# A change to a kernel

A Trainium2 kernel in raw Bass. Each change is traced through the code before it is run; then its result is given, and at the end why.

## The inputs

From the reference program:

~~~python
kernel_name = 'mk_dlrm_tower_d1_rec_r8_d1bef4'
~~~

The reference program's inputs, by name, type and shape:

~~~text
dense_ctx: float32 [2048, 16]
ids: int32 [2048, 26]
tbl_0: float32 [1250, 32]
tbl_1: float32 [1250, 32]
tbl_2: float32 [125000, 32]
tbl_3: float32 [125000, 32]
tbl_4: float32 [1000, 32]
tbl_5: float32 [1250, 32]
tbl_6: float32 [1250, 32]
tbl_7: float32 [1000, 32]
tbl_8: float32 [1250, 32]
tbl_9: float32 [1000, 32]
tbl_10: float32 [1250, 32]
tbl_11: float32 [12500, 32]
tbl_12: float32 [1250, 32]
tbl_13: float32 [12500, 32]
tbl_14: float32 [1250, 32]
tbl_15: float32 [125000, 32]
tbl_16: float32 [1250, 32]
tbl_17: float32 [1250, 32]
tbl_18: float32 [1250, 32]
tbl_19: float32 [1000, 32]
tbl_20: float32 [125000, 32]
tbl_21: float32 [12500, 32]
tbl_22: float32 [125000, 32]
tbl_23: float32 [12500, 32]
tbl_24: float32 [1000, 32]
tbl_25: float32 [1250, 32]
W_top1: float32 [272, 512]
b_top1: float32 [512]
W_top2: float32 [512, 256]
b_top2: float32 [256]
W_top3: float32 [256, 1]
L0_rec_W1: float32 [128, 26, 26]
L0_rec_b1: float32 [128]
L0_rec_W2: float32 [128, 128, 26]
L0_rec_b2: float32 [128]
~~~

## The kernel

This version passes the check below. Parts that the changes do not touch are left out, as marked.

~~~python
from contextlib import ExitStack
import concourse.bass as bass
from concourse import mybir
fp32 = mybir.dt.float32
int32 = mybir.dt.int32
bf16 = mybir.dt.bfloat16
fp32r = mybir.dt.float32r
ALU = mybir.AluOpType
ACT = mybir.ActivationFunctionType
NP = 128
B, F, K = 2048, 26, 32
H = 128
ND = 16
N1, N2 = 512, 256
TILES = B // NP
Q = NP // K
GROUPS = NP // Q
HALF = GROUPS // 2
UNIT = 4
UNITS = GROUPS // UNIT
BANK = 512
HF = F // 2
def tri(r):
    return r * (r + 1) // 2
NPAIR = tri(HF)
CONST = NPAIR
FIELD0 = 96
ROWS = FIELD0 + HF
ONE = F
TS = F + 1
LOW = 64
UPPER = CONST + 1 - LOW
SMALL = 7
TALL = 10
P28, N28 = 0, HF - 1
NU_LAST, MU_SMALL, MU_TALL = 0, 1, 1 + SMALL
P1, N1S = P28 + N28, 4
CROSS = [(0, 4), (4, 7), (7, 10), (10, 13)]
ONE_UPPER = [(1, 3), (2, 3)]
NPACK = P1 + N1S
KP = 96 + UPPER
V_ONE, V_P1 = 0, 1
V_OTHER = V_P1 + N1S
V_OWN = V_OTHER + HF
V_P28 = V_OWN + HF - SMALL
NV = V_P28 + N28
PARTS = 3
SHORTS = 3
def short_fields(rows):
    return sorted(sorted(range(F), key=lambda f: rows[f])[:SHORTS])
def build(nc, dense_ctx, ids, short_ids, tables, W_top1, b_top1, W_top2, b_top2, W_top3, W1, b1, W2, b2, out):
    ctx = ExitStack()
    with ctx:
        def sb(name, shape, dt=fp32):
            return ctx.enter_context(nc.sbuf_tensor(name, shape, dt))
        def sem(name):
            return ctx.enter_context(nc.semaphore(name))
        SHORT = short_fields([table.shape[0] for table in tables])
        SHORT_ROWS = tables[SHORT[0]].shape[0]
        assert all(tables[f].shape[0] == SHORT_ROWS for f in SHORT)
        CHUNK = max(n for n in range(1, NP + 1) if SHORT_ROWS % n == 0)
        CHUNKS = SHORT_ROWS // CHUNK
        idx = [sb(f"idx{n}", [NP, F], int32) for n in range(2)]
        emb = [sb(f"emb{n}", [NP, F * K]) for n in range(2)]
        embT = [sb(f"embT{n}", [NP, F * GROUPS]) for n in range(2)]
        diag = sb("diag", [NP, 2, GROUPS, Q, F + 1])
        PAIRS_SIZE, PACK_SIZE = 2 * HALF * 2 * ROWS, 2 * NPACK * NP
        work = sb("work", [NP, PAIRS_SIZE + PACK_SIZE])
        pairs = work[:, 0:PAIRS_SIZE].rearrange("p (n g c x) -> p n g c x", n=2, g=HALF, c=2)
        packs = work[:, PAIRS_SIZE:PAIRS_SIZE + PACK_SIZE].rearrange("p (n s b) -> p n s b", n=2, s=NPACK)
        t_area = sb("t_area", [NP, 2 * 2 * TS * NP])
        tsum = t_area[:, :].rearrange("p (n s b) -> p n s b", n=2, s=2 * TS)
        v = sb("v", [NP, NV, H])
        ident = sb("ident", [NP, NP])
        top1 = sb("top1", [NP, 2, N1])
        top1d = sb("top1d", [3 * K, N1 + N2], fp32r)
        top2_hi, top2_lo = (sb(f"top2_{part}", [NP, N1 // NP, N2], fp32r) for part in ("hi", "lo"))
        top3 = sb("top3", [NP, N2])
        b2k = sb("b2k", [NP, 1])
        denseT = sb("denseT", [3 * K, B], fp32r)
        z = sb("z", [NP, 2, NP])
        h1_hi, h1_lo = (sb(f"h1_{part}", [NP, N1], fp32r) for part in ("hi", "lo"))
        y = sb("y", [NP, TILES])
        yT = sb("yT", [TILES, NP])[:, :]
        zero = sb("zero", [NP, 1])
# ... lines 86 to 92 left out
        T_SIZE = 2 * TS * NP
        cut = [0, 0]
        def part_of_tsum(n, size):
            cut[n] += size
            assert cut[n] <= T_SIZE
            return t_area[:, n * T_SIZE + cut[n] - size:n * T_SIZE + cut[n]]
        w2raw = part_of_tsum(0, H * F).rearrange("p (i m) -> p i m", m=F)
        w1raw = part_of_tsum(0, F * F).rearrange("p (r c) -> p r c", c=F)
        w2T = part_of_tsum(1, F * H).rearrange("p (m h) -> p m h", h=H)
        w1p = part_of_tsum(1, 2 * (NPAIR + 1)).rearrange("p (c x) -> p c x", c=2)
        w1s = [part_of_tsum(1, F * HF).rearrange("p (y z) -> p y z", y=F) for c in range(2)]
        extra0 = sb("extra0", [NP, F, NPAIR])
        raw_tables, raw_left = (extra0[0:CHUNK, :, :].rearrange("p y x -> p (y x)")[:, n * SHORTS * CHUNKS * K:(n + 1) * SHORTS * CHUNKS * K]
                                .rearrange("p (j c k) -> p j c k", j=SHORTS, c=CHUNKS) for n in range(2))
        extra = [extra0[:, :, :], part_of_tsum(1, F * NPAIR).rearrange("p (y x) -> p y x", y=F)]
# ... lines 108 to 113 left out
        dense_hiT, dense_loT = (packs[:, 1, s:s + TILES * K // NP, :].rearrange("p s (t c) -> p (s t) c", c=K)
                                for s in (8, 12))
        psum = ctx.enter_context(nc.psum_tensor("psum", [NP, 8, BANK], fp32))
        z_ps, h1_ps, h2_ps, rows_ps = (psum[:, n, :] for n in range(4, 8))
        w1_in, w2_in, b1_in, b2_in = sem("w1_in"), sem("w2_in"), sem("b1_in"), sem("b2_in")
        dense_in, top_in = sem("dense_in"), sem("top_in")
        idx_in = [sem(f"idx_in{n}") for n in range(2)]
# ... lines 121 to 128 left out
        zero_ready, diag_zero = sem("zero_ready"), sem("diag_zero")
        dense_pad = sem("dense_pad")
        dense_ready = sem("dense_ready")
        dve_own = sem("dve_own")
        sym_ready = sem("sym_ready")
        prep_full = sem("prep_full")
        prep_out = sem("prep_out")
        extra_ready = sem("extra_ready")
        consts_ready = sem("consts_ready")
        embT_ready, diag_ready = sem("embT_ready"), sem("diag_ready")
        pairs_ready = sem("pairs_ready")
        pieces_out, packs_ready = sem("pieces_out"), sem("packs_ready")
        t_full, t_out = sem("t_full"), sem("t_out")
        z_full, z_out = sem("z_full"), sem("z_out")
        h1_full, h1_out = sem("h1_full"), sem("h1_out")
        top2_in, top2_ready = sem("top2_in"), sem("top2_ready")
        h1_lo_ready = sem("h1_lo_ready")
        h2_full, y_ready = sem("h2_full"), sem("y_ready")
        yT_full, yT_ready = sem("yT_full"), sem("yT_ready")
        stored = sem("stored")
        def rows_in(i, n, c):
            short = sum(f // HF == c for f in SHORT)
            return 16 * (HF - short) * (i + 1) + (16 * short if n == 0 else 0)
# ... lines 152 to 155 left out
        for j, (lo, hi) in enumerate(CROSS):
# ... lines 157 to 176 left out
        AFTER_MOVED = AFTER_W2T + F
        AFTER_V0 = AFTER_MOVED + (JOBS_W1 + len(v_jobs)) // 2
        PREPS = AFTER_MOVED + len(v_jobs)
        def prep_bank(n):
            return psum[:, 4 + n % 4, :]
        block = ctx.enter_context(nc.Block())
        @block.sync
        def _(eng):
            def load_idx(t, n):
                eng.dma_start(idx[n][:, :], ids[bass.ts(t, NP), :]).then_inc(idx_in[n], 16)
            def load_ids_all(t):
                src = short_ids[:, bass.ts(t, NP)].rearrange("(o j) b -> o j b", o=1)
                eng.dma_start(ids_all[:, :, :], src.broadcast_to([CHUNK, SHORTS, NP])).then_inc(ids_in, 16)
            load_idx(0, 0)
            load_idx(1, 1)
            eng.dma_start(w2raw.rearrange("p i m -> p (i m)"), W2.rearrange("h i m -> h (i m)")).then_inc(w2_in, 16)
            eng.dma_start(w1raw.rearrange("p r c -> p (r c)"), W1.rearrange("h r c -> h (r c)")).then_inc(w1_in, 16)
            for j in range(SHORTS):
                eng.dma_start(raw_tables[:, j].rearrange("p c k -> p (c k)"),
                              tables[SHORT[j]].rearrange("(p c) k -> p (c k)", c=CHUNKS)).then_inc(short_in, 16)
            load_ids_all(1)
            for c in range(2):
                eng.dma_start(w1p[:, c, NPAIR:NPAIR + 1], b1.rearrange("(h o) -> h o", o=1)).then_inc(b1_in, 16)
            eng.dma_start(b2k[:, :], b2.rearrange("(h o) -> h o", o=1)).then_inc(b2_in, 16)
            eng.wait_ge(dense_pad, 1)
            eng.dma_start(dense[:, :, 0:ND], dense_ctx.rearrange("(t p) c -> p t c", p=NP)).then_inc(dense_in, 16)
            eng.dma_start(top1[:, :, :], W_top1[0:2 * H, :].rearrange("(a p) n -> p a n", p=NP)).then_inc(top_in, 16)
            for at in (0, K, 2 * K):
                eng.dma_start(top_raw[at:at + ND, 0:N1], W_top1[2 * H:2 * H + ND, :]).then_inc(top_in, 16)
                eng.dma_start(top_raw[at + ND:at + ND + 1, N1:N1 + N2], b_top2.rearrange("(o n) -> o n", o=1)).then_inc(top_in, 16)
                eng.dma_start(top_raw[at + ND:at + ND + 1, 0:N1], b_top1.rearrange("(o n) -> o n", o=1)).then_inc(top_in, 16)
            eng.dma_start(top3[:, :], W_top3.rearrange("n o -> o n").broadcast_to([NP, N2])).then_inc(top_in, 16)
            eng.dma_start(top2_raw, W_top2.rearrange("(a p) n -> p a n", p=NP)).then_inc(top2_in, 16)
            def next_ids(i, n):
                t = 2 * i + n
                eng.wait_ge(embT_ready, 2 * t - 2)
                load_idx(t, n)
                load_ids_all(t)
            with eng.Fori(1, TILES // 2) as i:
                for n in range(2):
                    next_ids(i, n)
            eng.wait_ge(yT_ready, 1)
            eng.dma_start(out.rearrange("(t p) o -> t (p o)", p=NP), yT).then_inc(stored, 16)
            eng.wait_ge(stored, 16)
        LOADS_TOP = 11
        @block.gpsimd
        def _(eng):
            eng.memset(ident[:, :], 0.0).then_inc(ident_zero, 1)
            eng.wait_ge(ident_zero, 1)
            eng.affine_select(out=ident[:, :], in_=ident[:, :], compare_op=ALU.not_equal, fill=1.0, base=0,
                              pattern=[[-1, NP]], channel_multiplier=1).then_inc(ident_ready, 1)
            eng.iota(first_row_int[:, :], pattern=[[0, 1]], base=0, channel_multiplier=CHUNKS).then_inc(rows_known, 1)
            def gather(i, n):
                eng.wait_ge(idx_in[n], 16 * i + 16)
                eng.nop(nofuse=True)
                for f in range(F):
                    if f in SHORT and not (isinstance(i, int) and 2 * i + n == 0):
                        continue
                    eng.indirect_dma_start(
                        emb[n][:, f * K:(f + 1) * K], None, tables[f],
                        bass.IndirectOffsetOnAxis(ap=idx[n][:, f:f + 1], axis=0),
                    ).then_inc(gathered[n][f // HF], 16)
            gather(0, 0)
            gather(0, 1)
            with eng.Fori(1, TILES // 2) as i:
                for n in range(2):
                    eng.wait_ge(embT_ready, 2 * (2 * i + n - 1))
                    gather(i, n)
        @block.vector
        def _(eng):
# ... lines 247 to 253 left out
            own += 1
            eng.wait_ge(dve_own, own)
            w1t = w1raw.rearrange("p r c -> p c r")
            for c in range(2):
# ... lines 258 to 266 left out
            last.then_inc(sym_ready, 1)
            eng.wait_ge(diag_zero, 1)
            for q in range(Q):
                part = slice(K * q, K * q + K)
                nc.vector.memset(diag[part, :, :, q, ONE], 1.0)
            eng.wait_ge(dense_in, 16)
            nc.vector.tensor_copy(dense_hi.bitcast(fp32r), dense).then_inc(dve_own, 1)
            own += 1
            eng.wait_ge(dve_own, own)
            nc.vector.tensor_tensor(dense_lo, dense, dense_hi, ALU.subtract)
            nc.vector.transpose(dense_hiT.rearrange("p t c -> p (t c)"), dense_hi.rearrange("p t c -> p (t c)"))\
                .then_inc(dve_own, 1)
            own += 1
            eng.wait_ge(dve_own, own)
            nc.vector.transpose(dense_loT.rearrange("p t c -> p (t c)"), dense_lo.rearrange("p t c -> p (t c)"))\
                .then_inc(dve_own, 1)
            own += 1
            eng.wait_ge(dve_own, own)
            eng.wait_ge(top_in, 16 * LOADS_TOP)
            nc.vector.tensor_copy(top1d[:, :], top_raw[:, :]).then_inc(dve_own, 1)
            own += 1
            eng.wait_ge(dve_own, own)
            nc.vector.tensor_tensor(top1d[K:2 * K, :], top_raw[K:2 * K, :], top1d[K:2 * K, :].bitcast(fp32), ALU.subtract)
            nc.vector.memset(v[:, V_P1:V_P1 + N1S, :], 0.0)
# ... lines 291 to 314 left out
            def make_rows(t, n):
                eng.wait_ge(rows_full, t)
                for j, f in enumerate(SHORT):
                    last = nc.vector.tensor_reduce(
                        emb[n][:, f * K:f * K + K],
                        rows_ps[:, j * PARTS * K:(j + 1) * PARTS * K].rearrange("p (a k) -> p k a", a=PARTS),
                        mybir.AxisListType.X, ALU.add)
                last.then_inc(rows_ready, 1)
            make_onehot(1)
            for c in range(2):
                eng.wait_ge(prep_out, AFTER_W2T + HF * (c + 1))
                for x in range(HF):
                    halves = moved[:, c, x, x:F, x]
                    last = nc.vector.tensor_scalar(halves, halves, 0.5, None, ALU.mult)
                last.then_inc(dve_own, 1)
                own += 1
                eng.wait_ge(dve_own, own)
                by_x = moved[:, c].rearrange("p x y z -> p y z x")
                for r in range(HF):
# ... lines 334 to 340 left out
            eng.wait_ge(extra_ready, 2)
            nc.vector.memset(pairs[:, :, :, 0, CONST:FIELD0], 1.0)
            nc.vector.memset(pairs[:, :, :, 1, CONST:ROWS], 1.0)
            own_top2, own_zeros = own + 1, own + 2
            def split_top2():
                eng.wait_ge(top2_in, 16)
                nc.vector.tensor_copy(top2_hi[:, :, :], top2_raw).then_inc(dve_own, 1)
                eng.wait_ge(dve_own, own_top2)
                nc.vector.tensor_tensor(top2_lo[:, :, :], top2_raw, top2_hi[:, :, :].bitcast(fp32), ALU.subtract)\
                    .then_inc(top2_ready, 1)
            def zero_packs(n):
                nc.vector.memset(packs[:, n, :, :], 0.0).then_inc(dve_own, 1)
                eng.wait_ge(dve_own, own_zeros + n)
            def lay_out_dense(at, src):
                dst = denseT[at:at + K, :].rearrange("p (t q g) -> p q t g", q=Q, g=GROUPS)
                for q in range(Q):
                    last = nc.vector.tensor_copy(dst[:, q], src[K * q:K * q + K, :, :])
                last.then_inc(dense_ready, 1)
            def pack(t, n):
                if not (isinstance(t, int) and t < 2):
                    eng.wait_ge(z_full, t - 1)
                eng.wait_ge(t_out, UNITS * t + UNITS)
                for c in range(2):
                    first, second = 32 * 2 * c, 32 * (2 * c + 1)
                    own_at, other_at = c * TS + c * HF, c * TS + (1 - c) * HF
                    upper = slice(LOW, LOW + UPPER)
                    nc.vector.tensor_copy(packs[first:first + UPPER, n, P28:P28 + N28, :],
                                          tsum[upper, n, other_at:other_at + N28, :])
                    nc.vector.tensor_copy(packs[second:second + UPPER, n, P28 + NU_LAST, :],
                                          tsum[upper, n, other_at + N28, :])
                    nc.vector.tensor_copy(packs[second:second + tri(SMALL), n, P28 + MU_SMALL:P28 + MU_SMALL + SMALL, :],
                                          tsum[0:tri(SMALL), n, own_at:own_at + SMALL, :])
                    nc.vector.tensor_copy(packs[second:second + UPPER, n, P28 + MU_TALL:P28 + MU_TALL + HF - TALL, :],
                                          tsum[upper, n, own_at + TALL:own_at + HF, :])
                    quadrant, slot = ONE_UPPER[c]
                    nc.vector.tensor_copy(packs[32 * quadrant:32 * quadrant + UPPER, n, P1 + slot, :],
                                          tsum[upper, n, c * TS + ONE, :])
                for j, (lo, hi) in enumerate(CROSS):
                    last = nc.vector.tensor_copy(packs[32 * j:32 * j + HF, n, P1:P1 + hi - lo, :],
                                                 tsum[FIELD0:ROWS, n, HF + lo:HF + hi, :])
                last.then_inc(pieces_out, 1)
                eng.wait_ge(pieces_out, t + 1)
                for dst, src, count in ((HF, TS, HF), (SMALL, TS + HF + SMALL, HF - SMALL), (ONE, TS + ONE, 1)):
                    last = nc.vector.tensor_copy(tsum[LOW:2 * LOW, n, dst:dst + count, :],
                                                 tsum[0:LOW, n, src:src + count, :])
                last.then_inc(packs_ready, 1)
            def h1_low(t):
                eng.wait_ge(h1_out, t + 1)
                nc.vector.scalar_tensor_tensor(h1_lo[:, :], h1_ps, 0.0, h1_hi[:, :].bitcast(fp32), ALU.max,
                                               ALU.subtract).then_inc(h1_lo_ready, 1)
            def make_y(t):
                eng.wait_ge(h2_full, t + 1)
                nc.vector.scalar_tensor_tensor(h2_ps[:, 0:N2], h2_ps[:, 0:N2], 0.0, top3[:, :], ALU.max, ALU.mult,
                                               accum_out=y[:, bass.ds(t, 1)]).then_inc(y_ready, 1)
            def tile(t, i, n):
                if not (isinstance(t, int) and t < 1):
                    eng.wait_ge(rows_ready, t)
                e = embT[n][:, :].rearrange("p (m g) -> p g m", g=GROUPS)
                for c in range(2):
                    eng.wait_ge(gathered[n][c], rows_in(i, n, c))
                    if c == 0 and not (isinstance(t, int) and t < 2):
                        eng.wait_ge(diag_ready, t - 1)
                    nc.vector.transpose(embT[n][:, c * HF * K:(c + 1) * HF * K], emb[n][:, c * HF * K:(c + 1) * HF * K])\
                        .then_inc(embT_ready, 1)
                eng.wait_ge(embT_ready, 2 * t + 2)
                for half in range(2):
                    if not (isinstance(t, int) and t < 1):
                        eng.wait_ge(t_full, UNITS * t - UNITS + (UNITS // 2) * (half + 1))
                    g = slice(HALF * half, HALF * half + HALF)
                    for c in range(2):
                        for r in range(HF):
                            f = HF * c + r
                            last = nc.vector.tensor_tensor(pairs[:, half, :, c, tri(r):tri(r) + r + 1], e[:, g, HF * c:f + 1],
                                                           e[:, g, f:f + 1].broadcast_to([NP, HALF, r + 1]), ALU.mult)
                        if c == 0:
                            nc.vector.tensor_copy(pairs[:, half, :, 0, FIELD0:ROWS], e[:, g, 0:HF])
                        else:
                            last.then_inc(pairs_ready, 1)
                known = isinstance(t, int)
                if known and t == 0:
                    split_top2()
                    zero_packs(0)
                    for at, src in ((0, dense_hiT), (K, dense_hiT), (2 * K, dense_loT)):
                        lay_out_dense(at, src)
                if not known or t >= 3:
                    make_y(t - 3)
                if not known or t >= 1:
                    pack(t - 1, 1 - n)
                if known and t == 1:
                    eng.wait_ge(top2_ready, 1)
                    eng.wait_ge(dense_ready, 3)
                    zero_packs(1)
                if not known or t >= 2:
                    h1_low(t - 2)
                if not isinstance(t, int) or t + 1 < TILES:
                    make_rows(t + 1, 1 - n)
                if not isinstance(t, int) or t + 2 < TILES:
                    make_onehot(t + 2)
# ... lines 439 to 442 left out
                    tile(2 * i + n, i, n)
            for t in range(TILES - 2, TILES):
                tile(t, t // 2, t % 2)
            pack(TILES - 1, 1)
            make_y(TILES - 3)
            h1_low(TILES - 2)
            make_y(TILES - 2)
            h1_low(TILES - 1)
            make_y(TILES - 1)
            eng.wait_ge(yT_full, 1)
            nc.vector.tensor_copy(yT, h1_ps[0:TILES, 0:NP]).then_inc(yT_ready, 1)
        @block.scalar
        def _(eng):
            eng.wait_ge(zero_ready, 1)
            nc.scalar.copy(diag[:, :, :, :, :].rearrange("p n g q m -> p (n g q m)"),
                           zero[:, :].broadcast_to([NP, 2 * GROUPS * Q * (F + 1)])).then_inc(diag_zero, 1)
            for n, ms in enumerate(w2T_jobs):
                eng.wait_ge(prep_full, n + 1)
                nc.scalar.copy(w2T[:, ms[0]:ms[-1] + 1, :].rearrange("p m h -> p (m h)"),
                               prep_bank(n)[:, 0:len(ms) * H]).then_inc(prep_out, 1)
            for x in range(F):
                n = AFTER_W2T + x
                eng.wait_ge(prep_full, n + 1)
                nc.scalar.copy(moved[:, x // HF, x % HF, x % HF:F, :].rearrange("p y z -> p (y z)"),
                               prep_bank(n)[:, 0:(F - x % HF) * HF]).then_inc(prep_out, 1)
            def v_out(lo, hi):
                for n in range(lo, hi):
                    eng.wait_ge(prep_full, n + 1)
                    for a, count, row, end, at, s in v_jobs[n - AFTER_MOVED][1]:
                        last = nc.scalar.copy(v[at:at + end - row, s:s + count, :],
                                              prep_bank(n)[row:end, a * H:(a + count) * H].rearrange("p (s h) -> p s h", h=H))
                    last.then_inc(prep_out, 1)
            def fill_diag(t, n, quadrants=range(Q)):
                eng.wait_ge(embT_ready, 2 * t + 2)
                if not (isinstance(t, int) and t < 2):
                    eng.wait_ge(t_full, UNITS * t - UNITS)
                for q in quadrants:
                    part = slice(K * q, K * q + K)
                    last = nc.scalar.copy(diag[part, n, :, q, 0:F],
                                          embT[n][part, :].rearrange("p (m g) -> p g m", g=GROUPS))
                if Q - 1 in quadrants:
                    last.then_inc(diag_ready, 1)
            def unit_out(t, n, u):
                if u == 0 and not (isinstance(t, int) and t < 2):
                    eng.wait_ge(z_full, t - 1)
                    eng.wait_ge(packs_ready, t - 1)
                eng.wait_ge(t_full, UNITS * t + u + 1)
                src = psum[0:ROWS, 2 * (u % 2):2 * (u % 2) + 2, :].rearrange("p a (b c) -> p (a b) c", b=2)
                src = src[:, :, 0:Q * 2 * TS].rearrange("p g (q s) -> p g q s", q=Q)
                dst = tsum[0:ROWS, n].rearrange("p s (q g) -> p g q s", q=Q)[:, UNIT * u:UNIT * u + UNIT]
                nc.scalar.copy(dst, src).then_inc(t_out, 1)
            def z_move(t):
                if not (isinstance(t, int) and t < 1):
                    eng.wait_ge(h1_full, t)
                eng.wait_ge(z_full, t + 1)
                nc.scalar.copy(z[:, 0, :], z_ps[:, 0:NP])
                nc.scalar.activation(z[:, 1, :], z_ps[:, NP:2 * NP], ACT.Identity, bias=b2k[:, 0:1]).then_inc(z_out, 1)
            def h1_move(t):
                if not (isinstance(t, int) and t < 1):
                    eng.wait_ge(h2_full, t)
                eng.wait_ge(h1_full, t + 1)
                nc.scalar.activation(h1_hi[:, :], h1_ps, ACT.Relu).then_inc(h1_out, 1)
            def step(t, n):
                known = isinstance(t, int)
                if not known or t < TILES:
                    for u in range(UNITS // 2):
                        unit_out(t, n, u)
                if not known or t >= 2:
                    h1_move(t - 2)
                if not known or t < TILES:
                    for u in range(UNITS // 2, UNITS):
                        unit_out(t, n, u)
                        if known and t == 0:
                            fill_diag(1, 1, [u - UNITS // 2])
                if not known or 0 < t < TILES - 1:
                    fill_diag(t + 1, 1 - n)
                if not known or 1 <= t <= TILES:
                    z_move(t - 1)
            eng.wait_ge(consts_ready, 1)
            v_out(AFTER_MOVED, AFTER_V0)
            fill_diag(0, 0)
            v_out(AFTER_V0, PREPS)
            for t in range(4):
                step(t, t % 2)
            with eng.Fori(2, TILES // 2 - 1) as i:
                for n in range(2):
                    step(2 * i + n, n)
            for t in range(TILES - 2, TILES + 2):
                step(t, t % 2)
        @block.tensor
        def _(eng):
            def free_bank(n):
                if n >= 4:
                    eng.wait_ge(prep_out, n - 3)
            eng.wait_ge(ident_ready, 1)
            eng.wait_ge(w2_in, 16)
# ... lines 539 to 544 left out
            for x in range(F):
                n = AFTER_W2T + x
                eng.wait_ge(prep_out, max(n - 3, x // 4 + 1))
                nc.tensor.matmul(prep_bank(n)[:, 0:(F - x % HF) * HF], w2T[:, x, :],
                                 w1s[x // HF][:, x % HF:F, :].rearrange("p y z -> p (y z)"),
# ... lines 550 to 572 left out
            def t_units(t, n, half):
                eng.wait_ge(pairs_ready, 2 * t + half + 1)
                if half == 0:
                    eng.wait_ge(diag_ready, t + 1)
                for u in range(half * UNITS // 2, (half + 1) * UNITS // 2):
                    if u == 1 and (not isinstance(t, int) or t + 1 < TILES):
                        short_rows(t + 1)
                    if not (isinstance(t, int) and UNITS * t + u < 2):
                        eng.wait_ge(t_out, UNITS * t + u - 1)
                    for j in range(UNIT):
                        g = UNIT * u + j
                        at = (j % 2) * (BANK // 2)
                        dst = psum[0:ROWS, 2 * (u % 2) + j // 2, at:at + Q * 2 * TS]
                        dst = dst.rearrange("p (q s) -> p q s", q=Q)
                        for c in range(2):
                            last = nc.tensor.matmul(dst[:, :, c * TS:(c + 1) * TS], pairs[:, half, g % HALF, c, :],
                                                    diag[:, n, g, :, :], start=True, stop=True)
                    last.then_inc(t_full, 1)
            def cin(t, n):
                eng.wait_ge(packs_ready, t + 1)
                if isinstance(t, int) and t == 0:
                    eng.wait_ge(prep_out, PREPS)
                else:
                    eng.wait_ge(z_out, t)
                terms = [(V_ONE, tsum, ONE, 2 * LOW)] + [(V_P1 + a, packs, P1 + a, KP) for a in range(N1S)]
                for a, (s, src, slot, rows) in enumerate(terms):
                    nc.tensor.matmul(z_ps[:, 0:NP], v[0:rows, s, :], src[0:rows, n, slot, :],
                                     start=(a == 0), stop=(a == len(terms) - 1))
                terms = [(V_OTHER + nu, tsum, HF + nu, 2 * LOW) for nu in range(HF)]
                terms += [(V_OWN + mu - SMALL, tsum, mu, 2 * LOW) for mu in range(SMALL, HF)]
                terms += [(V_P28 + a, packs, P28 + a, KP) for a in range(N28)]
                for a, (s, src, slot, rows) in enumerate(terms):
                    last = nc.tensor.matmul(z_ps[:, NP:2 * NP], v[0:rows, s, :], src[0:rows, n, slot, :],
                                            start=(a == 0), stop=(a == len(terms) - 1))
                last.then_inc(z_full, 1)
            def short_rows(t):
                eng.wait_ge(onehot_ready, t)
                if isinstance(t, int) and t == 1:
                    eng.wait_ge(prep_out, PREPS)
                else:
                    eng.wait_ge(rows_ready, t - 1)
                for j in range(SHORTS):
                    for c in range(CHUNKS):
                        last = nc.tensor.matmul(rows_ps[:, j * PARTS * K:(j + 1) * PARTS * K], onehot[:, c, j, :],
                                                table_parts[:, j, c].rearrange("p a k -> p (a k)"),
                                                start=(c == 0), stop=(c == CHUNKS - 1))
                last.then_inc(rows_full, 1)
            def layer1(t):
                if isinstance(t, int) and t == 0:
                    eng.wait_ge(dense_ready, 3)
                eng.wait_ge(z_out, t + 1)
                if not (isinstance(t, int) and t < 1):
                    eng.wait_ge(h1_lo_ready, t)
                for a in range(N1 // NP):
                    dst = h1_ps[:, a * NP:(a + 1) * NP]
                    cols = slice(a * NP, (a + 1) * NP)
                    for s in range(2):
                        nc.tensor.matmul(dst, top1[:, s, cols], z[:, s, :], start=(s == 0), stop=False)
                    last = nc.tensor.matmul(dst, top1d[:, cols], denseT[:, bass.ts(t, NP)],
                                            start=False, stop=True)
                last.then_inc(h1_full, 1)
            def layer2(t):
                eng.wait_ge(h1_lo_ready, t + 1)
                if isinstance(t, int) and t == 0:
                    eng.wait_ge(top2_ready, 1)
                else:
                    eng.wait_ge(y_ready, t)
                dst = h2_ps[:, 0:N2]
                nc.tensor.matmul(dst, denseT[:, 0:NP], top1d[:, N1:N1 + N2], start=True, stop=False)
                for h1, top2 in ((h1_hi, top2_hi), (h1_lo, top2_hi), (h1_hi, top2_lo)):
                    for s in range(N1 // NP):
                        last = nc.tensor.matmul(dst, h1[:, s * NP:(s + 1) * NP], top2[:, s, :], start=False,
                                                stop=(h1 is h1_hi and top2 is top2_lo and s == N1 // NP - 1))
                last.then_inc(h2_full, 1)
            def step(t, n):
                known = isinstance(t, int)
                if not known or t < TILES:
                    t_units(t, n, 0)
                if not known or 2 <= t <= TILES:
                    layer1(t - 2)
                if not known or t < TILES:
                    t_units(t, n, 1)
                if not known or 2 <= t < TILES:
                    layer2(t - 2)
                if not known or t >= 1:
                    cin(t - 1, 1 - n)
            eng.wait_ge(consts_ready, 1)
            eng.wait_ge(top_in, 16 * LOADS_TOP)
            make_v()
            for t in range(4):
                step(t, t % 2)
            with eng.Fori(2, TILES // 2 - 1) as i:
                for n in range(2):
                    step(2 * i + n, n)
            for t in range(TILES - 2, TILES + 1):
                step(t, t % 2)
            layer2(TILES - 2)
            layer1(TILES - 1)
            layer2(TILES - 1)
            eng.wait_ge(y_ready, TILES)
            nc.tensor.transpose(h1_ps[0:TILES, 0:NP], y[:, :], ident[:, :]).then_inc(yT_full, 1)
def kernel(**inputs):
    import numpy as np
    import concourse.bacc as bacc
# ... lines 677 to 679 left out
    def dram(name):
        a = np.ascontiguousarray(inputs[name])
        arrays[f"in_{name}"] = a
        return nc.dram_tensor(f"in_{name}", a.shape, mybir.dt.from_np(a.dtype), kind="ExternalInput").ap()
    out = nc.dram_tensor("out_y", (B, 1), fp32, kind="ExternalOutput").ap()
# ... lines 685 to 692 left out
~~~

## The check

Each version is built for the chip and then run in the instruction-level simulator with its race detector on. The run must end, and the outputs must be finite and agree with the reference within bounds. A version can fail by a data race, a semaphore race, a deadlock, NaN or inf, wrong values, a read of memory that it has not written, or a refusal by the build. The simulator fills memory that was never written with NaN and refuses most reads of bytes that still belong to an earlier tile.

## Change 1, to the kernel above

~~~diff
--- before.py
+++ after.py
@@ -16,7 +16,7 @@
 Q = NP // K
 GROUPS = NP // Q
 HALF = GROUPS // 2
-UNIT = 4
+UNIT = 2
 UNITS = GROUPS // UNIT
 BANK = 512
 HF = F // 2
@@ -63,7 +63,7 @@
         idx = [sb(f"idx{n}", [NP, F], int32) for n in range(2)]
         emb = [sb(f"emb{n}", [NP, F * K]) for n in range(2)]
         embT = [sb(f"embT{n}", [NP, F * GROUPS]) for n in range(2)]
-        diag = sb("diag", [NP, 2, GROUPS, Q, F + 1])
+        diag = sb("diag", [NP, GROUPS, Q, F + 1])
         PAIRS_SIZE, PACK_SIZE = 2 * HALF * 2 * ROWS, 2 * NPACK * NP
         work = sb("work", [NP, PAIRS_SIZE + PACK_SIZE])
         pairs = work[:, 0:PAIRS_SIZE].rearrange("p (n g c x) -> p n g c x", n=2, g=HALF, c=2)
@@ -72,14 +72,14 @@
         tsum = t_area[:, :].rearrange("p (n s b) -> p n s b", n=2, s=2 * TS)
         v = sb("v", [NP, NV, H])
         ident = sb("ident", [NP, NP])
-        top1 = sb("top1", [NP, 2, N1])
+        top1_hi, top1_lo = (sb(f"top1_{part}", [NP, 2, N1], fp32r) for part in ("hi", "lo"))
         top1d = sb("top1d", [3 * K, N1 + N2], fp32r)
         top2_hi, top2_lo = (sb(f"top2_{part}", [NP, N1 // NP, N2], fp32r) for part in ("hi", "lo"))
         top3 = sb("top3", [NP, N2])
         b2k = sb("b2k", [NP, 1])
         denseT = sb("denseT", [3 * K, B], fp32r)
-        z = sb("z", [NP, 2, NP])
-        h1_hi, h1_lo = (sb(f"h1_{part}", [NP, N1], fp32r) for part in ("hi", "lo"))
+        z_hi, z_lo = (sb(f"z_{part}", [NP, 2, 2, NP], fp32r) for part in ("hi", "lo"))
+        h1_hi, h1_lo = (sb(f"h1_{part}", [NP, 2, N1], fp32r) for part in ("hi", "lo"))
         y = sb("y", [NP, TILES])
         yT = sb("yT", [TILES, NP])[:, :]
         zero = sb("zero", [NP, 1])
@@ -101,6 +101,7 @@
         w2T = part_of_tsum(1, F * H).rearrange("p (m h) -> p m h", h=H)
         w1p = part_of_tsum(1, 2 * (NPAIR + 1)).rearrange("p (c x) -> p c x", c=2)
         w1s = [part_of_tsum(1, F * HF).rearrange("p (y z) -> p y z", y=F) for c in range(2)]
+        top1_raw = part_of_tsum(0, 2 * N1).rearrange("p (a n) -> p a n", a=2)
         extra0 = sb("extra0", [NP, F, NPAIR])
         raw_tables, raw_left = (extra0[0:CHUNK, :, :].rearrange("p y x -> p (y x)")[:, n * SHORTS * CHUNKS * K:(n + 1) * SHORTS * CHUNKS * K]
                                 .rearrange("p (j c k) -> p j c k", j=SHORTS, c=CHUNKS) for n in range(2))
@@ -114,7 +115,8 @@
         dense_hiT, dense_loT = (packs[:, 1, s:s + TILES * K // NP, :].rearrange("p s (t c) -> p (s t) c", c=K)
                                 for s in (8, 12))
         psum = ctx.enter_context(nc.psum_tensor("psum", [NP, 8, BANK], fp32))
-        z_ps, h1_ps, h2_ps, rows_ps = (psum[:, n, :] for n in range(4, 8))
+        z_ps, rows_ps, h2_ps, yT_ps = (psum[:, n, :] for n in (2, 3, 6, 7))
+        h1_ps = psum[:, 4:6, :].rearrange("p c (a n b) -> p (c a) n b", n=2, b=NP)
         w1_in, w2_in, b1_in, b2_in = sem("w1_in"), sem("w2_in"), sem("b1_in"), sem("b2_in")
         dense_in, top_in = sem("dense_in"), sem("top_in")
         idx_in = [sem(f"idx_in{n}") for n in range(2)]
@@ -141,7 +143,9 @@
         t_full, t_out = sem("t_full"), sem("t_out")
         z_full, z_out = sem("z_full"), sem("z_out")
         h1_full, h1_out = sem("h1_full"), sem("h1_out")
+        top1_in, top1_ready = sem("top1_in"), sem("top1_ready")
         top2_in, top2_ready = sem("top2_in"), sem("top2_ready")
+        z_lo_ready = sem("z_lo_ready")
         h1_lo_ready = sem("h1_lo_ready")
         h2_full, y_ready = sem("h2_full"), sem("y_ready")
         yT_full, yT_ready = sem("yT_full"), sem("yT_ready")
@@ -200,7 +204,7 @@
             eng.dma_start(b2k[:, :], b2.rearrange("(h o) -> h o", o=1)).then_inc(b2_in, 16)
             eng.wait_ge(dense_pad, 1)
             eng.dma_start(dense[:, :, 0:ND], dense_ctx.rearrange("(t p) c -> p t c", p=NP)).then_inc(dense_in, 16)
-            eng.dma_start(top1[:, :, :], W_top1[0:2 * H, :].rearrange("(a p) n -> p a n", p=NP)).then_inc(top_in, 16)
+            eng.dma_start(top1_raw, W_top1[0:2 * H, :].rearrange("(a p) n -> p a n", p=NP)).then_inc(top1_in, 16)
             for at in (0, K, 2 * K):
                 eng.dma_start(top_raw[at:at + ND, 0:N1], W_top1[2 * H:2 * H + ND, :]).then_inc(top_in, 16)
                 eng.dma_start(top_raw[at + ND:at + ND + 1, N1:N1 + N2], b_top2.rearrange("(o n) -> o n", o=1)).then_inc(top_in, 16)
@@ -218,7 +222,7 @@
             eng.wait_ge(yT_ready, 1)
             eng.dma_start(out.rearrange("(t p) o -> t (p o)", p=NP), yT).then_inc(stored, 16)
             eng.wait_ge(stored, 16)
-        LOADS_TOP = 11
+        LOADS_TOP = 10
         @block.gpsimd
         def _(eng):
             eng.memset(ident[:, :], 0.0).then_inc(ident_zero, 1)
@@ -268,7 +272,7 @@
             eng.wait_ge(diag_zero, 1)
             for q in range(Q):
                 part = slice(K * q, K * q + K)
-                nc.vector.memset(diag[part, :, :, q, ONE], 1.0)
+                nc.vector.memset(diag[part, :, q, ONE], 1.0)
             eng.wait_ge(dense_in, 16)
             nc.vector.tensor_copy(dense_hi.bitcast(fp32r), dense).then_inc(dve_own, 1)
             own += 1
@@ -341,7 +345,13 @@
             eng.wait_ge(extra_ready, 2)
             nc.vector.memset(pairs[:, :, :, 0, CONST:FIELD0], 1.0)
             nc.vector.memset(pairs[:, :, :, 1, CONST:ROWS], 1.0)
-            own_top2, own_zeros = own + 1, own + 2
+            own_top1, own_top2, own_zeros = own + 1, own + 2, own + 3
+            def split_top1():
+                eng.wait_ge(top1_in, 16)
+                nc.vector.tensor_copy(top1_hi[:, :, :], top1_raw).then_inc(dve_own, 1)
+                eng.wait_ge(dve_own, own_top1)
+                nc.vector.tensor_tensor(top1_lo[:, :, :], top1_raw, top1_hi[:, :, :].bitcast(fp32), ALU.subtract)\
+                    .then_inc(top1_ready, 1)
             def split_top2():
                 eng.wait_ge(top2_in, 16)
                 nc.vector.tensor_copy(top2_hi[:, :, :], top2_raw).then_inc(dve_own, 1)
@@ -384,10 +394,17 @@
                     last = nc.vector.tensor_copy(tsum[LOW:2 * LOW, n, dst:dst + count, :],
                                                  tsum[0:LOW, n, src:src + count, :])
                 last.then_inc(packs_ready, 1)
-            def h1_low(t):
+            def z_low(t, n):
+                eng.wait_ge(z_out, t + 1)
+                nc.vector.tensor_tensor(z_lo[:, 0, n, :], z_ps[:, 0:NP], z_hi[:, 0, n, :].bitcast(fp32), ALU.subtract)
+                nc.vector.scalar_tensor_tensor(z_lo[:, 1, n, :], z_ps[:, NP:2 * NP], b2k[:, 0:1],
+                                               z_hi[:, 1, n, :].bitcast(fp32), ALU.add, ALU.subtract)\
+                    .then_inc(z_lo_ready, 1)
+            def h1_low(t, n):
                 eng.wait_ge(h1_out, t + 1)
-                nc.vector.scalar_tensor_tensor(h1_lo[:, :], h1_ps, 0.0, h1_hi[:, :].bitcast(fp32), ALU.max,
-                                               ALU.subtract).then_inc(h1_lo_ready, 1)
+                nc.vector.scalar_tensor_tensor(h1_lo[:, n, :].rearrange("p (a b) -> p a b", b=NP), h1_ps[:, :, n, :], 0.0,
+                                               h1_hi[:, n, :].bitcast(fp32).rearrange("p (a b) -> p a b", b=NP),
+                                               ALU.max, ALU.subtract).then_inc(h1_lo_ready, 1)
             def make_y(t):
                 eng.wait_ge(h2_full, t + 1)
                 nc.vector.scalar_tensor_tensor(h2_ps[:, 0:N2], h2_ps[:, 0:N2], 0.0, top3[:, :], ALU.max, ALU.mult,
@@ -418,20 +435,23 @@
                             last.then_inc(pairs_ready, 1)
                 known = isinstance(t, int)
                 if known and t == 0:
+                    split_top1()
                     split_top2()
                     zero_packs(0)
                     for at, src in ((0, dense_hiT), (K, dense_hiT), (2 * K, dense_loT)):
                         lay_out_dense(at, src)
-                if not known or t >= 3:
-                    make_y(t - 3)
+                if not known or t >= 2:
+                    z_low(t - 2, n)
+                if not known or t >= 4:
+                    make_y(t - 4)
                 if not known or t >= 1:
                     pack(t - 1, 1 - n)
                 if known and t == 1:
                     eng.wait_ge(top2_ready, 1)
                     eng.wait_ge(dense_ready, 3)
                     zero_packs(1)
-                if not known or t >= 2:
-                    h1_low(t - 2)
+                if not known or t >= 3:
+                    h1_low(t - 3, 1 - n)
                 if not isinstance(t, int) or t + 1 < TILES:
                     make_rows(t + 1, 1 - n)
                 if not isinstance(t, int) or t + 2 < TILES:
@@ -443,19 +463,23 @@
                     tile(2 * i + n, i, n)
             for t in range(TILES - 2, TILES):
                 tile(t, t // 2, t % 2)
+            z_low(TILES - 2, 0)
             pack(TILES - 1, 1)
+            make_y(TILES - 4)
+            h1_low(TILES - 3, 1)
             make_y(TILES - 3)
-            h1_low(TILES - 2)
-            make_y(TILES - 2)
-            h1_low(TILES - 1)
-            make_y(TILES - 1)
+            z_low(TILES - 1, 1)
+            for t in range(TILES - 2, TILES):
+                h1_low(t, t % 2)
+            for t in range(TILES - 2, TILES):
+                make_y(t)
             eng.wait_ge(yT_full, 1)
-            nc.vector.tensor_copy(yT, h1_ps[0:TILES, 0:NP]).then_inc(yT_ready, 1)
+            nc.vector.tensor_copy(yT, yT_ps[0:TILES, 0:NP]).then_inc(yT_ready, 1)
         @block.scalar
         def _(eng):
             eng.wait_ge(zero_ready, 1)
-            nc.scalar.copy(diag[:, :, :, :, :].rearrange("p n g q m -> p (n g q m)"),
-                           zero[:, :].broadcast_to([NP, 2 * GROUPS * Q * (F + 1)])).then_inc(diag_zero, 1)
+            nc.scalar.copy(diag[:, :, :, :].rearrange("p g q m -> p (g q m)"),
+                           zero[:, :].broadcast_to([NP, GROUPS * Q * (F + 1)])).then_inc(diag_zero, 1)
             for n, ms in enumerate(w2T_jobs):
                 eng.wait_ge(prep_full, n + 1)
                 nc.scalar.copy(w2T[:, ms[0]:ms[-1] + 1, :].rearrange("p m h -> p (m h)"),
@@ -472,63 +496,65 @@
                         last = nc.scalar.copy(v[at:at + end - row, s:s + count, :],
                                               prep_bank(n)[row:end, a * H:(a + count) * H].rearrange("p (s h) -> p s h", h=H))
                     last.then_inc(prep_out, 1)
-            def fill_diag(t, n, quadrants=range(Q)):
+            def fill_diag(t, n):
                 eng.wait_ge(embT_ready, 2 * t + 2)
-                if not (isinstance(t, int) and t < 2):
-                    eng.wait_ge(t_full, UNITS * t - UNITS)
-                for q in quadrants:
+                if not (isinstance(t, int) and t < 1):
+                    eng.wait_ge(t_full, UNITS * t)
+                for q in range(Q):
                     part = slice(K * q, K * q + K)
-                    last = nc.scalar.copy(diag[part, n, :, q, 0:F],
+                    last = nc.scalar.copy(diag[part, :, q, 0:F],
                                           embT[n][part, :].rearrange("p (m g) -> p g m", g=GROUPS))
-                if Q - 1 in quadrants:
-                    last.then_inc(diag_ready, 1)
+                last.then_inc(diag_ready, 1)
             def unit_out(t, n, u):
+                if u == 0 and isinstance(t, int) and t == 0:
+                    eng.wait_ge(top1_ready, 1)
                 if u == 0 and not (isinstance(t, int) and t < 2):
                     eng.wait_ge(z_full, t - 1)
                     eng.wait_ge(packs_ready, t - 1)
                 eng.wait_ge(t_full, UNITS * t + u + 1)
-                src = psum[0:ROWS, 2 * (u % 2):2 * (u % 2) + 2, :].rearrange("p a (b c) -> p (a b) c", b=2)
+                src = psum[0:ROWS, u % 2, :].rearrange("p (b c) -> p b c", b=UNIT)
                 src = src[:, :, 0:Q * 2 * TS].rearrange("p g (q s) -> p g q s", q=Q)
                 dst = tsum[0:ROWS, n].rearrange("p s (q g) -> p g q s", q=Q)[:, UNIT * u:UNIT * u + UNIT]
                 nc.scalar.copy(dst, src).then_inc(t_out, 1)
-            def z_move(t):
-                if not (isinstance(t, int) and t < 1):
-                    eng.wait_ge(h1_full, t)
+            def z_move(t, i, n):
+                if not (isinstance(i, int) and i < 1):
+                    eng.wait_ge(h1_full, i)
                 eng.wait_ge(z_full, t + 1)
-                nc.scalar.copy(z[:, 0, :], z_ps[:, 0:NP])
-                nc.scalar.activation(z[:, 1, :], z_ps[:, NP:2 * NP], ACT.Identity, bias=b2k[:, 0:1]).then_inc(z_out, 1)
-            def h1_move(t):
-                if not (isinstance(t, int) and t < 1):
-                    eng.wait_ge(h2_full, t)
-                eng.wait_ge(h1_full, t + 1)
-                nc.scalar.activation(h1_hi[:, :], h1_ps, ACT.Relu).then_inc(h1_out, 1)
-            def step(t, n):
+                nc.scalar.copy(z_hi[:, 0, n, :], z_ps[:, 0:NP])
+                nc.scalar.activation(z_hi[:, 1, n, :], z_ps[:, NP:2 * NP], ACT.Identity, bias=b2k[:, 0:1]).then_inc(z_out, 1)
+            def h1_move(t, i, n):
+                if not (isinstance(t, int) and t < 2):
+                    eng.wait_ge(h2_full, t - 1)
+                eng.wait_ge(h1_full, i + 1)
+                nc.scalar.activation(h1_hi[:, n, :].rearrange("p (a b) -> p a b", b=NP), h1_ps[:, :, n, :],
+                                     ACT.Relu).then_inc(h1_out, 1)
+            def step(t, i, n):
                 known = isinstance(t, int)
                 if not known or t < TILES:
                     for u in range(UNITS // 2):
                         unit_out(t, n, u)
-                if not known or t >= 2:
-                    h1_move(t - 2)
+                if not known or t >= 3:
+                    h1_move(t - 3, i - 2 + n, 1 - n)
                 if not known or t < TILES:
                     for u in range(UNITS // 2, UNITS):
                         unit_out(t, n, u)
-                        if known and t == 0:
-                            fill_diag(1, 1, [u - UNITS // 2])
-                if not known or 0 < t < TILES - 1:
+                if not known or t < TILES - 1:
                     fill_diag(t + 1, 1 - n)
-                if not known or 1 <= t <= TILES:
-                    z_move(t - 1)
+                if not known or t >= 1:
+                    z_move(t - 1, i - 1 + n, 1 - n)
             eng.wait_ge(consts_ready, 1)
             v_out(AFTER_MOVED, AFTER_V0)
             fill_diag(0, 0)
             v_out(AFTER_V0, PREPS)
-            for t in range(4):
-                step(t, t % 2)
-            with eng.Fori(2, TILES // 2 - 1) as i:
+            for t in range(6):
+                step(t, t // 2, t % 2)
+            with eng.Fori(3, TILES // 2 - 1) as i:
                 for n in range(2):
-                    step(2 * i + n, n)
-            for t in range(TILES - 2, TILES + 2):
-                step(t, t % 2)
+                    step(2 * i + n, i, n)
+            for t in range(TILES - 2, TILES + 1):
+                step(t, t // 2, t % 2)
+            for n in range(2):
+                h1_move(TILES - 2 + n, TILES // 2 - 1, n)
         @block.tensor
         def _(eng):
             def free_bank(n):
@@ -581,19 +607,19 @@
                         eng.wait_ge(t_out, UNITS * t + u - 1)
                     for j in range(UNIT):
                         g = UNIT * u + j
-                        at = (j % 2) * (BANK // 2)
-                        dst = psum[0:ROWS, 2 * (u % 2) + j // 2, at:at + Q * 2 * TS]
+                        at = j * (BANK // UNIT)
+                        dst = psum[0:ROWS, u % 2, at:at + Q * 2 * TS]
                         dst = dst.rearrange("p (q s) -> p q s", q=Q)
                         for c in range(2):
                             last = nc.tensor.matmul(dst[:, :, c * TS:(c + 1) * TS], pairs[:, half, g % HALF, c, :],
-                                                    diag[:, n, g, :, :], start=True, stop=True)
+                                                    diag[:, g, :, :], start=True, stop=True)
                     last.then_inc(t_full, 1)
             def cin(t, n):
                 eng.wait_ge(packs_ready, t + 1)
                 if isinstance(t, int) and t == 0:
                     eng.wait_ge(prep_out, PREPS)
                 else:
-                    eng.wait_ge(z_out, t)
+                    eng.wait_ge(z_lo_ready, t)
                 terms = [(V_ONE, tsum, ONE, 2 * LOW)] + [(V_P1 + a, packs, P1 + a, KP) for a in range(N1S)]
                 for a, (s, src, slot, rows) in enumerate(terms):
                     nc.tensor.matmul(z_ps[:, 0:NP], v[0:rows, s, :], src[0:rows, n, slot, :],
@@ -607,9 +633,7 @@
                 last.then_inc(z_full, 1)
             def short_rows(t):
                 eng.wait_ge(onehot_ready, t)
-                if isinstance(t, int) and t == 1:
-                    eng.wait_ge(prep_out, PREPS)
-                else:
+                if not (isinstance(t, int) and t == 1):
                     eng.wait_ge(rows_ready, t - 1)
                 for j in range(SHORTS):
                     for c in range(CHUNKS):
@@ -617,21 +641,23 @@
                                                 table_parts[:, j, c].rearrange("p a k -> p (a k)"),
                                                 start=(c == 0), stop=(c == CHUNKS - 1))
                 last.then_inc(rows_full, 1)
-            def layer1(t):
-                if isinstance(t, int) and t == 0:
+            def layer1(i):
+                if isinstance(i, int) and i == 0:
                     eng.wait_ge(dense_ready, 3)
-                eng.wait_ge(z_out, t + 1)
-                if not (isinstance(t, int) and t < 1):
-                    eng.wait_ge(h1_lo_ready, t)
+                    eng.wait_ge(top1_ready, 1)
+                else:
+                    eng.wait_ge(h1_lo_ready, 2 * i)
+                eng.wait_ge(z_lo_ready, 2 * i + 2)
                 for a in range(N1 // NP):
-                    dst = h1_ps[:, a * NP:(a + 1) * NP]
+                    dst = h1_ps[:, a, :, :].rearrange("p n b -> p (n b)")
                     cols = slice(a * NP, (a + 1) * NP)
-                    for s in range(2):
-                        nc.tensor.matmul(dst, top1[:, s, cols], z[:, s, :], start=(s == 0), stop=False)
-                    last = nc.tensor.matmul(dst, top1d[:, cols], denseT[:, bass.ts(t, NP)],
-                                            start=False, stop=True)
+                    nc.tensor.matmul(dst, top1d[:, cols], denseT[:, bass.ts(i, 2 * NP)], start=True, stop=False)
+                    for top1, z in ((top1_hi, z_hi), (top1_lo, z_hi), (top1_hi, z_lo)):
+                        for s in range(2):
+                            last = nc.tensor.matmul(dst, top1[:, s, cols], z[:, s, :, :].rearrange("p n b -> p (n b)"),
+                                                    start=False, stop=(z is z_lo and s == 1))
                 last.then_inc(h1_full, 1)
-            def layer2(t):
+            def layer2(t, n):
                 eng.wait_ge(h1_lo_ready, t + 1)
                 if isinstance(t, int) and t == 0:
                     eng.wait_ge(top2_ready, 1)
@@ -641,36 +667,36 @@
                 nc.tensor.matmul(dst, denseT[:, 0:NP], top1d[:, N1:N1 + N2], start=True, stop=False)
                 for h1, top2 in ((h1_hi, top2_hi), (h1_lo, top2_hi), (h1_hi, top2_lo)):
                     for s in range(N1 // NP):
-                        last = nc.tensor.matmul(dst, h1[:, s * NP:(s + 1) * NP], top2[:, s, :], start=False,
+                        last = nc.tensor.matmul(dst, h1[:, n, s * NP:(s + 1) * NP], top2[:, s, :], start=False,
                                                 stop=(h1 is h1_hi and top2 is top2_lo and s == N1 // NP - 1))
                 last.then_inc(h2_full, 1)
-            def step(t, n):
+            def step(t, i, n):
                 known = isinstance(t, int)
                 if not known or t < TILES:
                     t_units(t, n, 0)
-                if not known or 2 <= t <= TILES:
-                    layer1(t - 2)
+                if n == 1 and (not known or t >= 3):
+                    layer1(i - 1)
                 if not known or t < TILES:
                     t_units(t, n, 1)
-                if not known or 2 <= t < TILES:
-                    layer2(t - 2)
+                if not known or t >= 3:
+                    layer2(t - 3, 1 - n)
                 if not known or t >= 1:
                     cin(t - 1, 1 - n)
             eng.wait_ge(consts_ready, 1)
             eng.wait_ge(top_in, 16 * LOADS_TOP)
             make_v()
             for t in range(4):
-                step(t, t % 2)
+                step(t, t // 2, t % 2)
             with eng.Fori(2, TILES // 2 - 1) as i:
                 for n in range(2):
-                    step(2 * i + n, n)
+                    step(2 * i + n, i, n)
             for t in range(TILES - 2, TILES + 1):
-                step(t, t % 2)
-            layer2(TILES - 2)
-            layer1(TILES - 1)
-            layer2(TILES - 1)
+                step(t, t // 2, t % 2)
+            layer1(TILES // 2 - 1)
+            for n in range(2):
+                layer2(TILES - 2 + n, n)
             eng.wait_ge(y_ready, TILES)
-            nc.tensor.transpose(h1_ps[0:TILES, 0:NP], y[:, :], ident[:, :]).then_inc(yT_full, 1)
+            nc.tensor.transpose(yT_ps[0:TILES, 0:NP], y[:, :], ident[:, :]).then_inc(yT_full, 1)
 def kernel(**inputs):
     import numpy as np
     import concourse.bacc as bacc
~~~

### Trace

1. The diff, hunk by hunk.
- `UNIT = 2`: UNITS goes from 8 to 16.
- `diag` loses its parity dimension.
- `top1`, `z` and `h1` become fp32r hi/lo pairs; `z` and `h1` gain a parity dimension.
- `top1_raw` is cut from tsum half 0 (1024 floats).
- PSUM: z_ps bank 2, rows_ps bank 3, h1_ps banks 4-5, h2_ps bank 6, yT_ps bank 7.
- New semaphores: top1_in, top1_ready, z_lo_ready. LOADS_TOP becomes 10.
- Vector: `split_top1`, `z_low`, `h1_low(t, n)` one tile later, `make_y(t-4)`, a new tail.
- Scalar: `fill_diag` waits on the previous tile; `h1_move` moves to t-3; `z_move` takes a pair index.
- Tensor: units in banks 0/1, `layer1(i)` per tile pair, `layer2(t-3)`, and `short_rows(1)` without its prep_out wait.

2. Space. diag shrinks by 32*4*27*4 = 13824 bytes. top1 adds 4096, z adds 3072 and h1 adds 4096, so the total shrinks. In tsum half 0 the printed parts are 3328 + 676 + 1024 = 5028 of 6912. Lines 108 to 113 may cut more; they are left out, so the assertion cannot be fully evaluated.

3. Unit geometry. `at = j * (BANK // UNIT)` gives 0 and 256, each with 4*54 = 216 columns, so both fit one bank. Unit k = 16t+u uses bank k%2 and waits `t_out >= k-1`, so unit k-2 has been read. Scalar reads `u % 2` with b=2, c=256, and dst slots 2u..2u+1: the same groups. Half 0 is u 0..7, g 0..15, matching `g % HALF`. The pairs wait, 16t-16+8(half+1), covers the units that read that half.

4. Can single-buffered diag be overwritten early? `fill_diag(t)` waits `t_full >= 16t`, all units of tile t-1. Its step places it after unit_out(t-1, 15), so there is no cycle. t_units waits `diag_ready >= t+1`. Column ONE is set once and the fill writes 0:F only. Vector's embT reuse waits diag_ready t-1, still the count after tile t-2's fill.

5. top1_raw. Sync loads it on top1_in. `split_top1` waits 16, copies hi, waits own_top1 = own+1, subtracts, and increments top1_ready. own_top2 = own+2 and own_zeros = own+3 follow issue order. unit_out(0,0,0) overwrites tsum half 0 only after `top1_ready >= 1`. Vector tile 0 reaches split_top1 without t_full or t_out, so no deadlock arises. LOADS_TOP is 3*3+1 = 10, which agrees.

6. PSUM reuse after prep. prep_bank covers 4-7; z_ps and rows_ps are now outside it, so the wait dropped from short_rows(1) guarded a bank it no longer writes. make_v is partly left out, but prep_bank is fixed at 4-7. layer1(0) and layer2(0) in step 3 follow cin(0), which waits `prep_out >= PREPS`.

7. z path. z_move(t-1, i-1+n, 1-n): at t=4 (i=2, n=0) it is tile 3, pair 1, parity 1; at t=5 it is tile 4, pair 2, parity 0. It waits h1_full for the pair before, so layer1 has read z_hi and z_lo. z_low waits `z_out >= t+1`; cin(t) waits `z_lo_ready >= t`, so z_ps is free of both readers, and scalar's next read follows that cin. `b2k` on Vector is read after z_out, behind Scalar's own read of it.

8. h1 path. h1_move(t-3, i-2+n, 1-n): t=3 gives tile 0, pair 0; t=4 gives tile 1, pair 0, parity 1; step 16 gives tile 13, pair 6. Writing h1_hi[n] waits h2_full t-1, so layer2(t-2), the last reader of that parity, is done. h1_lo follows by h1_out. layer1(i) waits `h1_lo_ready >= 2i`, so both tiles are consumed. `h1_ps` merges (c a) at stride 256; each 256-column group lies within bank 4 or 5. The second group's start clears bits as the Trainium skill's PSUM page says, but the first group is already complete, so its data stands.

9. Operands. Vector's z_low and h1_low each take one PSUM tensor and one SBUF tensor; outputs are 4-byte SBUF. layer1 matches fp32r with fp32r: lhsT [128,128] and rhs [128,256], or [96,128] with [96,256] for dense. The stop falls on z_lo, s=1.

10. Progress at a middle tile, t=2i+1. Tensor runs half 0, then layer1(i-1), needing z_low(2i-1), which Vector issues after the pairs. Those pairs wait only t_full 16t, from the step before. Scalar's h1_move(2i-2) follows units 0..7, then h1_low and layer2(2i-2) follow. make_y(2i-3) needs layer2(2i-3) from step 2i. No cycle closes. Vector's peeled loop is left out.

11. Tail. Vector: z_low(14), pack(15), make_y(12), h1_low(13), make_y(13), z_low(15), h1_low(14), h1_low(15), make_y(14), make_y(15). Tensor: step 16 issues layer2(13) and cin(15), then layer1(7), layer2(14), layer2(15). Scalar: h1_move(13), z_move(15), h1_move(14), h1_move(15). cin(15) needs packs_ready 16 and z_lo_ready 15, both issued earlier. layer2(15) needs y_ready 15 from make_y(14). All end, and y is complete at 16.

12. Do Scalar and Vector meet in h1_ps? In the body, h1_move(t-2) in step t+1 follows unit_out(t+1, 7), which needs pairs of tile t+1, behind h1_low(t-3) on Vector's queue, so the reads are separated. At the tail this fails: h1_out 15 releases h1_low(14), while h1_move(15) waits only `h2_full >= 14` and h1_full 8. Both read banks 4-5 on all partitions, in disjoint columns. h1_low(12) against h1_move(13) also has no order.

13. Weight of step 12. No bytes are written, so there is no byte-level race and values stand without a bank rule. The Trainium skill's PSUM page counts reads against reads by two engines as a collision on the chip. Whether the simulator's detector reports two reads as a bank conflict is not shown by any line.

14. Forecast. Counts, buffers and progress close everywhere printed. The riskiest new access is Vector's h1_ps read beside Scalar's read of the other parity; in the body the pairs_ready chain closes it, at the tail only its being read-only does. A pass is the more likely result, with a bank conflict at the tail as the main alternative.

Verdict before the run: it passes the check (chance of passing: 66 in 100).

### Result

The version failed with a data race.

~~~text
PsumBankConflict: PSUM bank conflict (core 0): DVE READ(psum) and the earlier Activation READ(psum) both use PSUM bank 4, partitions 0-31, and nothing orders them: the earlier instruction is Activation instruction #458 and engine DVE is only synchronized with Activation instructions through #457.
Prior Instruction I-2243 : ACT Activation wait:S[h1_full]>=8 out=[dt.float32r@h1_hi_set+512:[[1024, 128], [1, 512]]] in=[dt.float32@psum_set+2176:[[4096, 128], [256, 4], [1, 128]], 0, 1, 0] func=ActivationFunctionType.Relu  update:S[h1_out]++1
Current Instruction I-1526 : DVE TensorScalarPtr wait:S[h1_out]>=15 out=[dt.float32r@h1_lo_set:[[1024, 128], [1, 512]]] in=[dt.float32@psum_set+2048:[[4096, 128], [256, 4], [1, 128]], 0, dt.float32@h1_hi_set:[[1024, 128], [1, 512]]] op0=AluOpType.max reverse0=False op1=AluOpType.subtract reverse1=False apply_transpose=False is_tensor_scalar_addr=False is_scalar_tensor_tensor=True is_tensor_tensor_scan=False negate_second_output=False  update:S[h1_lo_ready]++1
~~~

## Trying a fix

Step 12 found it at the tail. I-1526 is `h1_low(14)`, waiting `h1_out` 15, so DVE knows Activation through #457. I-2243, `h1_move(15)`, is #458, at 2176 against 2048 in bank 4. DVE must wait for 16; the step's pair 12/13 is already ordered.

~~~diff
--- before.py
+++ after.py
@@ -470,4 +470,5 @@
             make_y(TILES - 3)
             z_low(TILES - 1, 1)
+            eng.wait_ge(h1_out, TILES)
             for t in range(TILES - 2, TILES):
                 h1_low(t, t % 2)
~~~

Count 16 puts `h1_move(15)` before `h1_low(14)`. That move needs `h2_full` 14 and `h1_full` 8, whose Vector inputs, `make_y(12)`, `h1_low(13)` and `z_low(15)`, precede the new wait, so no cycle arises. `h1_low(12)` precedes `h1_move(13)` through `layer2(12)`, `cin(14)` and `z_move(14)`; pair 13/14 is ordered likewise through `layer2(13)`, `cin(15)` and `z_move(15)`. Only a hidden fault in the last layer or the values remains, so a pass is likely. Chance of passing: 92 in 100.

The patched version passed the check.

The run confirms that `eng.wait_ge(h1_out, TILES)` cures the reported conflict and closes no cycle; the patched version was not run on a chip. The cause's "DVE must wait for 16" is too strong: either order of the two reads would do. What is given up is that `layer2(14)`, behind `h1_low(14)`, can no longer start before `h1_move(15)` has finished.

## Why change 1 failed

Two reads of one PSUM bank and quadrant by different engines have to be ordered, as the message shows; disjoint columns do not exempt them. In the first kernel, `layer1(t)` waited `h1_lo_ready` t before `h1_move(t)` could pass `h1_full` t+1. Now `layer1(7)` fills tiles 14 and 15 together, so one count admits both moves. On a chip, the Trainium skill's PSUM page reports a collision error and mostly wrong data read.

The trace in hindsight. Step 12 found the right pair. Step 13 then weighed it wrongly: it set "values stand without a bank rule" against the finding. The bank rule it cited in the same step includes reads against reads, and the page that it names says that colliding reads return wrong data. With the race detector on, the finding should have carried the forecast. Step 14 is false in saying that at the tail being read-only closes the access: it closes nothing, since two reads of one bank and quadrant need an order too. Step 1 is also false on `h1`, without bearing on the result: `h1_hi` and `h1_lo` were already an fp32r pair and gain only the parity dimension.

Step 12 was also false in saying that `h1_low(12)` against `h1_move(13)` has no order. In Tensor's step 15, `layer2(12)` waits `h1_lo_ready >= 13` and precedes `cin(14)`; Scalar's `z_move(14)` waits `z_full >= 15` for that `cin` before `h1_move(13)`. After `z_move(15)`, no such chain through a later tile exists. That second fault was not real, so the patched version needs no line for it.

To carry over. Accesses by two engines to the same PSUM bank and quadrant need an order, reads against reads included. When a change puts two tiles into the same banks, check that one engine's read of one tile is ordered, either way, with the other engine's read of the other tile, especially in the tail, where later work no longer links the queues.
